# A change to a kernel

A Trainium2 kernel in raw Bass. Each change is traced through the code before it is run; then its result is given, and at the end why.

## The inputs

The reference program's inputs, by name, type and shape:

~~~text
L0_attn_x: float32 [2, 512, 256]
L0_attn_Wq: float32 [3, 256, 256]
L0_attn_Wk: float32 [3, 256, 256]
L0_attn_Wv: float32 [3, 256, 256]
L0_attn_fc_w: float32 [256, 256]
L0_attn_fc_b: float32 [256]
L0_ffn_W_up: float32 [1024, 256]
L0_ffn_W_gate: float32 [1024, 256]
L0_ffn_W_down: float32 [256, 1024]
L1_attn_W_Q: float32 [16, 256, 128]
L1_attn_W_K: float32 [16, 256, 128]
L1_attn_W_V: float32 [16, 256, 128]
L1_attn_W_O: float32 [16, 128, 256]
L1_attn_b_Q: float32 [16, 128]
L1_attn_b_K: float32 [16, 128]
L1_attn_b_V: float32 [16, 128]
L1_attn_b_O: float32 [256]
L1_ffn_weight: float32 [256, 256]
L1_ffn_bias: float32 [256]
~~~

## The kernel

This version passes the check below. Parts that the changes do not touch are left out, as marked.

~~~python
from contextlib import ExitStack
import concourse.bass as bass
from concourse import mybir
F32 = mybir.dt.float32
F32R = mybir.dt.float32r
BF16 = mybir.dt.bfloat16
ALU = mybir.AluOpType
ACT = mybir.ActivationFunctionType
AX = mybir.AxisListType
RADD = bass.bass_isa.ReduceOp.add
P = 128
D = 256
KD = D // P
HALVES = 2
SEQ = 512
CT = SEQ // P
TILES = HALVES * CT
EPS = 1e-5
H0 = 3
WARM = 8
DE = 1024
ECH = DE // P
FFN_STEPS = HALVES * ECH
QUAD = P // CT
MOVED = 10
STORES = 16 * 2
LOADS = 16 * CT
H1 = 16
DH = 128
PAIRS = H1 // 2
WINDOWS = 2 * H1
QSCALE = float(1.0 / (DH ** 0.5))
MASKED = 1e30
HIGHEST = 3.0e38
W_COLS = KD * 2 * DH
PACK = 4 * W_COLS
BIASES = 6
QMAX = 127.0
QMIN = -128.0
ROUND = 1.5 * 2.0 ** 23
def build(nc, x, wq0, wk0, wv0, fcT, fcb, wupT, wgateT, wdownT, pack1, bias_all, bo1, qw, qb, out):
    ctx = ExitStack()
    with ctx:
        def sb(name, shape, dt=F32, where=ctx):
            return where.enter_context(nc.sbuf_tensor(name, shape, dt))
        def sem(name):
            return ctx.enter_context(nc.semaphore(name))
        X = sb("X", [P, TILES, D])
        XN = sb("XN", [P, CT, D])
# ... lines 50 to 72 left out
        stage = sb("stage", [P, PACK])
        W_hi0 = sb("W_hi0", [P, 3, KD, 2 * DH], F32R)
        W_lo0 = sb("W_lo0", [P, 3, KD, 2 * DH], F32R)
        WO_hi0 = sb("WO_hi0", [P, 2, D], F32R)
        WO_lo0 = sb("WO_lo0", [P, 2, D], F32R)
# ... lines 78 to 110 left out
        BT = [sb(f"BT{i}", [P, MOVED, P], F32, memb) for i in range(2)]
        MV = [sb(f"MV{i}", [P, MOVED, P], F32, memb) for i in range(2)]
        memb.close()
        XQ1 = sb("XQ1", [P, CT, D])
        XQ2 = sb("XQ2", [P, CT, D])
        XQ_b = sb("XQ_b", [P, TILES, D], BF16)
        XQT = sb("XQT", [P, TILES, KD, P], BF16)
        OUT = sb("OUT", [P, TILES, D])
        Q_hi = sb("Q_hi", [P, 2, SEQ], F32R)
        Q_lo = sb("Q_lo", [P, 2, SEQ], F32R)
        K_hi = sb("K_hi", [P, 2, SEQ], F32R)
        K_lo = sb("K_lo", [P, 2, SEQ], F32R)
        V_hi = sb("V_hi", [P, TILES, 2 * DH], F32R)
        V_lo = sb("V_lo", [P, TILES, 2 * DH], F32R)
        SM = sb("SM", [P, 2, SEQ])
        PR = sb("PR", [P, CT, SEQ])
        PT_hi = [sb(f"PT_hi{i}", [P, CT, SEQ], F32R) for i in range(2)]
        PT_lo = [sb(f"PT_lo{i}", [P, CT, SEQ], F32R) for i in range(2)]
        memf = ExitStack()
        SIL = sb("SIL", [P, 3, SEQ], F32, memf)
        HID = sb("HID", [P, 3, SEQ], F32, memf)
        HID_hi = sb("HID_hi", [P, 3, SEQ], F32R, memf)
        HID_lo = sb("HID_lo", [P, 3, SEQ], F32R, memf)
        memf.close()
        Z_hi = [sb(f"Z_hi{i}", [P, 2, SEQ], F32R) for i in range(2)]
        Z_lo = [sb(f"Z_lo{i}", [P, 2, SEQ], F32R) for i in range(2)]
        nmax1 = sb("nmax1", [P, CT])
        sum1 = sb("sum1", [P, CT])
        rec1 = sb("rec1", [P, CT])
        xam = sb("xam", [P, TILES])
        xs = sb("xs", [P, TILES])
        xinv = sb("xinv", [P, TILES])
        W_hi = [W_hi0, sb("W_hi1", [P, 3, KD, 2 * DH], F32R)]
        W_lo = [W_lo0, sb("W_lo1", [P, 3, KD, 2 * DH], F32R)]
        WO_hi = [WO_hi0, sb("WO_hi1", [P, 2, D], F32R)]
        WO_lo = [WO_lo0, sb("WO_lo1", [P, 2, D], F32R)]
        turned_dram = nc.dram_tensor("turned_dram", (2, P, MOVED, P), F32, kind="Internal").ap()
        bank = [ctx.enter_context(nc.psum_tensor(f"bank{i}", [P, 512], F32)) for i in range(8)]
# ... lines 149 to 174 left out
        pj_psum, pj_hi, pj_lo = sem("pj_psum"), sem("pj_hi"), sem("pj_lo")
# ... lines 176 to 181 left out
        z_psum, z_hi, z_free = sem("z_psum"), sem("z_hi"), sem("z_free")
        o_psum, o_free = sem("o_psum"), sem("o_free")
        q_absmax, q_scale, q_inv, q_clip, q_round = (
            sem(n) for n in ("q_absmax", "q_scale", "q_inv", "q_clip", "q_round"))
        q_ready, qt_psum, qt_done, y_psum = (sem(n) for n in ("q_ready", "qt_psum", "qt_done", "y_psum"))
        y_scaled, y_weighted = sem("y_scaled"), sem("y_weighted")
        y_product = sem("y_product")
        y_done = sem("y_done")
        block = ctx.enter_context(nc.Block())
        def steps(text):
            return [(step[0], int(step[1])) for step in text.split()]
        FIRST_MOVED, LAST_MOVED = 0, WINDOWS - 7
        STEADY_PE = (steps("S0 O0 S1 Q0 S2 K1 S3 B0 V2"),
                     steps("S0 Q0 S1 O0 S2 K1 S3 B0 V2"))
        STEADY_ACT = (steps("W2 S0 C3 C2 Q0 S1 C1 C0 S2 K1 B0 S3"),
                      steps("W2 S0 C3 C2 Q0 S1 C1 C0 S2 K1 B0 S3"))
        STEADY_DVE = (steps("S0 U3 W2 S1 Q0 S2 O0 G0 G1 G2 R0 K1 S3 B0 G3 R1 U0 U1 U2"),
                      steps("S0 U3 W2 S1 Q0 S2 O0 G0 G1 G2 R0 K1 S3 B0 G3 R1 U0 U1 U2"))
        EVEN_PE = steps("T0 T1 S0 O0 T2 T3 S1 Q0 S2 O1 K1 A0 S3 V2")
        EVEN_ACT = steps("T0 T1 W2 S0 T2 T3 S1 Q0 S2 K1 A0 S3")
        EVEN_DVE = steps("T0 T1 S0 W2 O0 T2 T3 S1 Q0 S2 O1 R0 K1 S3 A0 R1")
        ODD_PE = steps("T0 T1 S0 Q0 T2 T3 S1 S2 K1 A0 S3 V2")
        ODD_ACT = steps("T0 T1 W2 S0 Q0 T2 T3 S1 S2 K1 A0 S3")
        PE_ORDER = {w: STEADY_PE[w % 2] for w in range(1, LAST_MOVED + 1)} | {
            0: steps("S0 S1 Q0 S2 K1 S3 V2"),
            WINDOWS - 6: steps("T0 T1 S0 O0 S1 T2 T3 Q0 S2 K1 B0 S3 V2 A0"),
            WINDOWS - 5: EVEN_PE,
            WINDOWS - 4: EVEN_PE,
            WINDOWS - 3: ODD_PE,
            WINDOWS - 2: steps("T0 T1 S0 S1 O0 S2 T2 T3 S3 O1"),
            WINDOWS - 1: steps("T0 T1 B0 T2 A0 T3 O0 A1 O1 I0 I1")}
        ACT_ORDER = {w: STEADY_ACT[w % 2] for w in range(1, LAST_MOVED + 1)} | {
            0: steps("W2 S0 S1 Q0 S2 K1 S3"),
            WINDOWS - 6: steps("W2 T0 T1 S0 C3 C2 C1 C0 S1 T2 Q0 S2 T3 K1 B0 S3 A0"),
            WINDOWS - 5: EVEN_ACT,
            WINDOWS - 4: EVEN_ACT,
            WINDOWS - 3: ODD_ACT,
            WINDOWS - 2: steps("T0 T1 S0 S1 T2 S2 T3 W2 S3"),
            WINDOWS - 1: steps("T0 T1 B0 T2 A0 T3 A1 X0 I0 I1")}
        DVE_ORDER = {w: STEADY_DVE[w % 2] for w in range(1, LAST_MOVED)} | {
            0: steps("U3 S0 W2 S1 Q0 S2 R0 K1 S3 R1 U0 U1 U2"),
            LAST_MOVED: steps("S0 U3 W2 S1 Q0 S2 O0 G0 G1 G2 R0 K1 S3 B0 G3 R1"),
            WINDOWS - 6: steps("S0 W2 T0 T1 O0 S1 G3 T2 Q0 S2 T3 R0 K1 B0 S3 R1 A0"),
            WINDOWS - 5: EVEN_DVE,
            WINDOWS - 4: steps("T0 T1 S0 W2 O0 T2 T3 S1 L0 Q0 S2 O1 L1 R0 K1 S3 A0 R1 L2"),
            WINDOWS - 3: steps("T0 T1 S0 W2 N0 Q0 T2 T3 S1 N1 S2 R0 K1 N2 S3 A0 R1 N3"),
            WINDOWS - 2: steps("T0 T1 S0 S1 X0 S2 T2 R0 T3 W2 S3 O0 R1 X1 X2 O1"),
            WINDOWS - 1: steps("T0 T1 B0 T2 A0 T3 X3 O0")}
        ORDERS = {"pe": PE_ORDER, "act": ACT_ORDER, "dve": DVE_ORDER}
        HALF_OF = [b for _ in range(PAIRS - 2) for b in range(HALVES)] + [0, 0, 1, 1]
        PAIR_OF = [p for p in range(PAIRS - 2) for _ in range(HALVES)] + [PAIRS - 2, PAIRS - 1] * 2
        FIRST_GROUP = [PAIR_OF.index(p) for p in range(PAIRS)]
        def place(w):
            return PAIR_OF[w // 2], HALF_OF[w // 2], w % 2
        def loads_v(w):
            return w % 2 == 0 and w // 2 + 1 in FIRST_GROUP[1:]
        def loads_k(w):
            return w % 2 == 1 and (w + 3) // 2 in FIRST_GROUP[1:]
        def loads_o(w):
            if w == WINDOWS - 6:
                return PAIRS - 1
            return PAIR_OF[(w + 1) // 2] if w % 2 == 1 and (w + 1) // 2 in FIRST_GROUP[1:PAIRS - 1] else 0
        def s_bank(w, c):
            return bank[2 + c] if by_dma(w) and by_dma(w - 1) else bank[2 + c % 2]
        def by_dma(w):
            return FIRST_MOVED <= w <= LAST_MOVED
        def moved_blocks(c):
            return slice((0, 1, 3, 6)[c], (1, 3, 6, MOVED)[c])
        def moved_windows(w):
            return max(0, min(w, LAST_MOVED + 1) - FIRST_MOVED)
        def turns(w):
            return CT * (w - moved_windows(w))
        def out_part(w, c):
            if w > LAST_MOVED + 2:
                return w // 2 - (w < WINDOWS - 1), c
            if w == LAST_MOVED + 2:
                return w // 2 - 1, c
            return (w - 3) // 2 if w % 2 else (w - 4) // 2, 1 - w % 2
        def window_work(engine, w):
            for kind, c in ORDERS[engine][w]:
                if w <= 2 and kind == "O":
                    continue
                yield kind, c
        LN_BANKS = {0: (0, 1), 1: (0, 1), 2: (0, 1), 3: (0, 1), 4: (0, 1), 5: (6, 7)}
        GF_USES = 2 * H0
        def y_use(s, j):
            return GF_USES + (j if s == 0 else 2 + 6 * (s - 1) + CT + j)
        def v_use(s, m):
            return GF_USES + 2 + 6 * s + m
        def pj0_bank(use):
            return bank[3 + use % 3]
        QUANTISED = ((0, CT), (CT, CT + 2), (CT + 2, TILES))
        Y_BANKS = (1, 0, 1, 0, 2, 1, 3, 0)
        def q_bank(t, n=1):
            k = (0, 1, 6, 4)[t // 2]
            return bank[k][:].bitcast(BF16)[:, t % 2 * D:(t % 2 + n) * D]
        GROUPS = ((0, CT), (CT, CT + 2), (CT + 2, TILES))
        def out_bank(g, r):
            last_groups = {WINDOWS // 2 - 2: 0, WINDOWS // 2 - 1: 5}
            return bank[last_groups.get(g, 7) if r == 1 else 7]
        def split_mm(pe, dst, a_hi, a_lo, b_hi, b_lo, first, last, share=False):
            pe.matmul(dst, a_hi, b_hi, start=first, stop=False, skip_group_check=share)
            pe.matmul(dst, a_hi, b_lo, start=False, stop=False, skip_group_check=share)
            return pe.matmul(dst, a_lo, b_hi, start=False, stop=last, skip_group_check=share)
        def half_cols(b, c=0, n=CT):
            return slice(b * SEQ + c * P, b * SEQ + (c + n) * P)
        @block.sync
        def _(sp):
# ... lines 290 to 293 left out
            for h in range(H0):
                sp.dma_start(Wv_sb[:, KD * h:KD * (h + 1), :],
                             wv0[h].rearrange("(k p) e -> p k e", p=P)).then_inc(ld_v0[h], 16)
            sp.dma_start(X[:, CT:TILES, :], x[1].rearrange("(c p) d -> p c d", p=P)).then_inc(ld_x[1], 16)
            for dst, row in ((fcb_bc, fcb), (bo_bc, bo1), (qb_bc, qb)):
                sp.dma_start(dst[:], row.rearrange("(a d) -> a d", a=1).to_broadcast([P, D])).then_inc(ld_bias, 16)
# ... lines 300 to 305 left out
            def load_part(p, part):
                cols = slice(part * W_COLS, (part + 1) * W_COLS)
                sp.dma_start(stage[:, cols], pack1[p][:, cols]).then_inc(ld_pack[part], 16)
# ... lines 309 to 346 left out
            for ready, count, t0, t1 in stores:
                sp.wait_ge(ready, count)
                rows = slice(t0 % CT * P, (t0 % CT + t1 - t0) * P)
                sp.dma_start(out[t0 // CT, rows, :].rearrange("(c p) d -> p c d", p=P),
                             OUT[:, t0:t1, :]).then_inc(st_out, 16)
            sp.wait_ge(st_out, 16 * len(stores))
        @block.tensor
        def _(pe):
            def layernorm_turn(k):
                b = k % 2
                b0, b1 = LN_BANKS[k]
                for c in range(CT):
                    pe.wait_ge(ln_norm, CT * k + c + 1)
                    for j, bk in enumerate((b0, b1)):
                        mm = pe.transpose(bank[bk][:, c * P:(c + 1) * P], XN[:, c, j * P:(j + 1) * P], ident[:])
                mm.then_inc(xt_psum, 1)
# ... lines 363 to 386 left out
            def int8_weights():
                pe.wait_ge(qw_diag, 1)
                for j in range(KD):
                    mm = pe.matmul(bank[6][:, j * P:(j + 1) * P], ones[:], diag[:, j, :], start=True, stop=True)
                mm.then_inc(qw_psum, 1)
                pe.wait_ge(qw_diag, 2)
                turned = bank[7][:].bitcast(BF16)
                for o in range(KD):
                    for d in range(KD):
                        mm = pe.transpose(turned[:, d * D + o * P:d * D + (o + 1) * P],
                                          wq_b[:, o, d * P:(d + 1) * P], ident_b[:])
                mm.then_inc(qw_psum, 1)
            def project_y(s):
                b, h = divmod(s, H0)
                pe.wait_ge(xt_lo, 2 * (b + 1))
                for j in range(KD):
                    use = y_use(s, j)
                    pe.wait_ge(pj0_done, use - 2)
                    for k in range(KD):
                        mm = split_mm(pe, pj0_bank(use)[:], GF_hi[:, h, k, j * P:(j + 1) * P],
                                      GF_lo[:, h, k, j * P:(j + 1) * P], XT_hi[:, k, half_cols(b)],
                                      XT_lo[:, k, half_cols(b)], k == 0, k == KD - 1)
                    mm.then_inc(pj0_psum, 1)
            def scores0(s, m):
                b, h = divmod(s, H0)
                i = CT * s + m
                if i >= 3:
                    pe.wait_ge(s0_exp, i - 2)
                if i == 2 * CT:
                    pe.wait_ge(xt_lo, 4)
                for k in range(KD):
                    mm = split_mm(pe, bank[i % 3][:], XT_hi[:, k, half_cols(b, m, 1)], XT_lo[:, k, half_cols(b, m, 1)],
                                  Y_hi[:, k, :], Y_lo[:, k, :], k == 0, k == KD - 1)
                mm.then_inc(s0_psum, 1)
            def values0(s, m):
                b, h = divmod(s, H0)
                use = v_use(s, m)
                pe.wait_ge(pj0_done, use - 2)
                for k in range(KD):
                    mm = split_mm(pe, pj0_bank(use)[:, 0:D], XT_hi[:, k, half_cols(b, m, 1)],
                                  XT_lo[:, k, half_cols(b, m, 1)], GF_hi[:, H0 + h, k, :], GF_lo[:, H0 + h, k, :],
                                  k == 0, k == KD - 1)
                mm.then_inc(pj0_psum, 1)
# ... lines 430 to 503 left out
            def project_qk(w, which):
                p, b, h = place(w)
                if 3 * w + which >= 2:
                    pe.wait_ge(pj_lo, 3 * w + which - 1)
                for k in range(KD):
                    cols = slice(h * DH, (h + 1) * DH)
                    mm = split_mm(pe, bank[(3 * w + which) % 2][:], W_hi[p % 2][:, which, k, cols],
                                  W_lo[p % 2][:, which, k, cols], XT_hi[:, k, half_cols(b)],
                                  XT_lo[:, k, half_cols(b)], k == 0, k == KD - 1)
                mm.then_inc(pj_psum, 1)
            def project_v(w):
                p, b, part = place(w)
                pe.wait_ge(pj_lo, 3 * w + 1)
                for i in range(2):
                    c = 2 * part + i
                    for k in range(KD):
                        mm = split_mm(pe, bank[(3 * w + 2) % 2][:, i * 2 * DH:(i + 1) * 2 * DH],
                                      XT_hi[:, k, half_cols(b, c, 1)], XT_lo[:, k, half_cols(b, c, 1)],
                                      W_hi[p % 2][:, 2, k, :], W_lo[p % 2][:, 2, k, :], k == 0, k == KD - 1)
                mm.then_inc(pj_psum, 1)
            def scores(w, c):
# ... lines 525 to 532 left out
                dst = s_bank(w, c)
                cols = slice(c * P, (c + 1) * P)
                pe.matmul(dst[:, 0:n], Q_hi[:, slot, cols], K_hi[:, slot, 0:n], start=True, stop=False)
                pe.matmul(dst[:, 0:n], Q_hi[:, slot, cols], K_lo[:, slot, 0:n], start=False, stop=False)
                pe.matmul(dst[:, 0:n], Q_lo[:, slot, cols], K_hi[:, slot, 0:n], start=False,
                          stop=True).then_inc(s_psum, 1)
            def turn(w, c):
                pe.wait_ge(p_norm, 4 * w + c + 1)
                if turns(w) > 0 or c > 1:
                    pe.wait_ge(t_free, turns(w) + c - 1)
                for j in range(c + 1):
                    mm = pe.transpose(bank[4 + c % 2][:, j * P:(j + 1) * P], PR[:, c, j * P:(j + 1) * P], ident[:])
                mm.then_inc(t_psum, 1)
            def attend(w):
                g, h = divmod(w, 2)
                if by_dma(w):
                    pe.wait_ge(mv_lo, CT * moved_windows(w + 1))
                else:
                    pe.wait_ge(t_free, turns(w + 1))
                pe.wait_ge(z_free, w + 1)
                if h == 0:
                    pe.wait_ge(pj_lo, 6 * (g + 1))
                for j in range(CT):
                    q0 = j * P
                    v = (slice(None), CT * (g % 2) + j, slice(h * DH, (h + 1) * DH))
                    mm = split_mm(pe, bank[6][:, q0:SEQ], V_hi[v], V_lo[v], PT_hi[w % 2][:, j, q0:SEQ],
                                  PT_lo[w % 2][:, j, q0:SEQ],
                                  j == 0, j == CT - 1, share=True)
                mm.then_inc(z_psum, 1)
            def attend_half(r):
                w = WINDOWS - 1
                g, h = divmod(w, 2)
                pe.wait_ge(t_free, turns(w) + 2 + 2 * r)
                for j in range(2 * r + 2):
                    cols = slice(max(2 * r, j) * P, 2 * (r + 1) * P)
                    v = (slice(None), CT * (g % 2) + j, slice(h * DH, (h + 1) * DH))
                    mm = split_mm(pe, bank[2 + r][:, cols], V_hi[v], V_lo[v], PT_hi[w % 2][:, j, cols],
                                  PT_lo[w % 2][:, j, cols],
                                  j == 0, j == 2 * r + 1, share=True)
                mm.then_inc(z_psum, 1)
            def project_out(g, r):
                p = PAIR_OF[g]
                if r == 0:
                    pe.wait_ge(wb_dve, p + 1)
                    pe.wait_ge(wb_pool, p + 1)
                    pe.wait_ge(z_free, 2 * g + 3)
                elif g == WINDOWS // 2 - 1:
                    pe.wait_ge(z_free, WINDOWS + 2)
                pe.wait_ge(o_free, 2 * g + r + (out_bank(g, r) is bank[7]))
                for i in range(2):
                    cols = slice((2 * r + i) * P, (2 * r + i + 1) * P)
                    for h in range(2):
                        mm = split_mm(pe, out_bank(g, r)[:, i * D:(i + 1) * D], Z_hi[g % 2][:, h, cols], Z_lo[g % 2][:, h, cols],
                                      WO_hi[p % 2][:, h, :], WO_lo[p % 2][:, h, :], h == 0, h == 1)
                mm.then_inc(o_psum, 1)
            def int8_turn(t0, t1):
                for t in range(t0, t1):
                    pe.wait_ge(q_ready, t + 1)
                    for k in range(KD):
                        mm = pe.transpose(q_bank(t)[:, k * P:(k + 1) * P], XQ_b[:, t, k * P:(k + 1) * P], ident_b[:])
                    mm.then_inc(qt_psum, 1)
            def int8_product(t0, t1):
                for t in range(t0, t1):
                    pe.wait_ge(qt_done, CT if t < CT else t + 1)
                    if t >= 2:
                        pe.wait_ge(y_scaled, min(t - 1, CT))
                    for k in range(KD):
                        mm = pe.matmul(bank[Y_BANKS[t]][:, 0:D], XQT[:, t, k, :], wqT[:, k, :],
                                       start=(k == 0), stop=(k == KD - 1))
                    mm.then_inc(y_psum, 1)
            def window(w):
                p = PAIR_OF[w // 2]
                for kind, c in window_work("pe", w):
                    if kind == "T":
                        turn(w, c)
                    elif kind == "S":
                        scores(w + 1, c)
                    elif kind == "A" and w < WINDOWS - 1:
                        attend(w)
                    elif kind == "A":
                        attend_half(c)
                    elif kind == "B":
                        attend(w - 1)
                    elif kind == "V":
                        pe.wait_ge(wa_pool, 2 * PAIR_OF[w // 2 + 1] + 2)
                        project_v(w + 2)
                    elif kind == "O":
                        project_out(*out_part(w, c))
                    elif kind in "QK":
                        q = PAIR_OF[w // 2 + 1]
                        if kind == "K":
                            pe.wait_ge(wa_pool, 2 * q + 1)
                        else:
                            pe.wait_ge(wa_dve, q + 1)
                        if kind == "Q" and w == 0:
                            pe.wait_ge(z_free, 1)
                            pe.wait_ge(o_free, 1)
                        project_qk(w + 2, c)
                    elif kind == "I" and c == 0:
                        int8_turn(0, CT)
                    elif kind == "I":
                        int8_product(0, CT)
# ... lines 635 to 656 left out
        def _(act):
# ... lines 658 to 661 left out
            def layernorm_hi(k):
                b = k % 2
                act.wait_ge(xt_psum, k + 1)
                for j, bk in enumerate(LN_BANKS[k]):
                    act.copy(XT_hi[:, j, half_cols(b)], bank[bk][:]).then_inc(xt_hi, 1)
# ... lines 667 to 672 left out
            def y_hi(s):
                for j in range(KD):
                    use = y_use(s, j)
                    act.wait_ge(pj0_psum, use + 1)
                    act.copy(Y_hi[:, j, :], pj0_bank(use)[:]).then_inc(pj0_hi, 1)
            y_hi(0)
            for s in range(HALVES * H0):
                def exp0(m):
                    i = CT * s + m
                    act.wait_ge(s0_max, i + 1)
                    if s > 0:
                        act.wait_ge(e0_lo, CT * (s - 1) + m + 1)
                    act.activation(E0[:, m, :], bank[i % 3][:], ACT.Exp, bias=nmax0[:, m:m + 1], scale=1.0,
                                   accum_out=sum0[:, m:m + 1]).then_inc(s0_exp, 1)
                def e_hi(m):
                    act.wait_ge(s0_exp, CT * s + m + 1)
                    act.copy(E0_hi[:, m, :], E0[:, m, :]).then_inc(e0_hi, 1)
                def v_hi(m):
                    use = v_use(s, m)
                    act.wait_ge(pj0_psum, use + 1)
                    act.wait_ge(r0, CT * s + m + 1)
                    act.activation(V0_hi[:, m, :], pj0_bank(use)[:, 0:D], ACT.Copy,
                                   scale=rec0[:, m:m + 1]).then_inc(pj0_hi, 1)
# ... lines 696 to 717 left out
            def silu(q):
                act.wait_ge(up_psum, q + 1)
                if q >= 3:
                    act.wait_ge(prod_done, q - 2)
                act.activation(SIL[:, q % 3, :], bank[2 + q % 2][:], ACT.Silu, scale=tscale[:, 0:1]).then_inc(silu_done, 1)
            def hidden_hi(q):
                act.wait_ge(prod_done, q + 1)
                if q >= 3:
                    act.wait_ge(down_done, q - 2)
                act.copy(HID_hi[:, q % 3, :], HID[:, q % 3, :]).then_inc(hid_hi, 1)
# ... lines 728 to 735 left out
                if q == ECH - 2:
                    layernorm_hi(3)
                if q == FFN_STEPS - 2:
                    layernorm_hi(4)
            act.wait_ge(table_set, 1)
            act.activation(table[:], neg_half[:, 0:1], ACT.Exp)
            hidden_hi(FFN_STEPS - 1)
            def project_hi(w, which):
                p, b, h = place(w)
                act.wait_ge(pj_psum, 3 * w + which + 1)
                src = bank[(3 * w + which) % 2][:]
                if which == 2:
                    t0 = CT * (w // 2 % 2) + 2 * h
                    ins = act.copy(V_hi[:, t0:t0 + 2, :].rearrange("p t e -> p (t e)"), src)
                else:
                    dst = (Q_hi, K_hi)[which][:, w % 2, :]
                    ins = act.activation(dst, src, ACT.Identity, bias=bias1[:, p, 2 * which + h:2 * which + h + 1],
                                         scale=1.0)
                ins.then_inc(pj_hi, 1)
            def exp1(w, c):
                act.wait_ge(s_max, 4 * w + c + 1)
                act.activation(PR[:, c, 0:(c + 1) * P], SM[:, c % 2, 0:(c + 1) * P], ACT.Exp,
                               bias=nmax1[:, c:c + 1], scale=-1.0, accum_out=sum1[:, c:c + 1]).then_inc(s_exp, 1)
            def probs_hi(w, c):
                act.wait_ge(t_psum, turns(w) + c + 1)
                act.copy(PT_hi[w % 2][:, 0:c + 1, c * P:(c + 1) * P],
                         bank[4 + c % 2][:, 0:(c + 1) * P].rearrange("p (j q) -> p j q", q=P)).then_inc(pt_hi, 1)
            def moved_hi(w, c):
                if c == CT - 1:
                    act.wait_ge(moved[w % 2], LOADS * ((w - FIRST_MOVED) // 2 + 1))
                act.copy(PT_hi[w % 2][:, 0:c + 1, c * P:(c + 1) * P], MV[w % 2][:, moved_blocks(c), :]).then_inc(mv_hi, 1)
            def z_high(w):
                p, b, h = place(w)
                g = w // 2
                act.wait_ge(z_psum, w + 1)
                act.activation(Z_hi[g % 2][:, h, :], bank[6][:], ACT.Identity, bias=bias1[:, p, 4 + h:5 + h],
                               scale=1.0).then_inc(z_hi, 1)
            def z_high_half(r):
                p, b, h = place(WINDOWS - 1)
                g = WINDOWS // 2 - 1
                cols = slice(2 * r * P, 2 * (r + 1) * P)
                act.wait_ge(z_psum, WINDOWS + r)
                act.activation(Z_hi[g % 2][:, h, cols], bank[2 + r][:, cols], ACT.Identity, bias=bias1[:, p, 4 + h:5 + h],
                               scale=1.0).then_inc(z_hi, 1)
            def quantised(g):
                t0, t1 = QUANTISED[g]
                act.wait_ge(q_round, g + 1)
                for t in range(t0, t1, 2):
                    act.activation(XQ_b[:, t:t + 2, :], XQ2[:, t % CT:t % CT + 2, :], ACT.Copy, bias=-ROUND,
                                   scale=1.0).then_inc(q_ready, 2)
            def int8_turned(g):
                for t in range(*QUANTISED[g], 2):
                    act.wait_ge(qt_psum, t + 2)
                    act.copy(XQT[:, t:t + 2, :, :].rearrange("p t k n -> p (t k n)"), q_bank(t, 2)).then_inc(qt_done, 2)
# ... lines 790 to 798 left out
            def scale_tokens():
                act.wait_ge(q_scale, 1)
                for t in range(CT):
                    act.wait_ge(y_psum, t + 1)
                    act.activation(OUT[:, t, :], bank[Y_BANKS[t]][:, 0:D], ACT.Copy,
                                   scale=xs[:, t:t + 1]).then_inc(y_scaled, 1)
            def window(w):
                p = PAIR_OF[w // 2]
                for kind, c in window_work("act", w):
                    if kind == "T":
                        probs_hi(w, c)
                    elif kind == "S":
                        exp1(w + 1, c)
                    elif kind == "A" and w < WINDOWS - 1:
                        z_high(w)
                    elif kind == "C":
                        moved_hi(w - 1, c)
                    elif kind == "A":
                        z_high_half(c)
                    elif kind == "B":
                        z_high(w - 1)
                    elif kind in "QK":
                        project_hi(w + 2, c)
                    elif kind == "W":
                        if w == 0:
                            layernorm_hi(5)
                        project_hi(w + 1, c)
                    elif kind == "X":
                        quantised(0)
                    elif kind == "I" and c == 0:
                        int8_turned(0)
                    elif kind == "I":
                        scale_tokens()
            for w in range(WINDOWS):
# ... lines 833 to 837 left out
        def _(pool):
# ... lines 839 to 849 left out
            def rstd(k, c0=0, c1=CT):
                pool.wait_ge(ln_var, k + 1 + (c0 > 0))
                pool.tensor_tensor(ln_rs[:, c0:c1], ln_ve[:, c0:c1], neg_half[:, c0:c1], ALU.pow).then_inc(ln_rstd, 1)
            def add_bias(k, bias, c0=0, c1=CT):
                b = k % 2
                pool.wait_ge(ln_norm, CT * k + c1)
                for c in range(c0, c1):
                    t = CT * b + c
                    pool.tensor_tensor(X[:, t, :], X[:, t, :], bias[:], ALU.add).then_inc(x_biased, 1)
# ... lines 859 to 862 left out
            for s in range(HALVES * H0):
# ... lines 864 to 868 left out
                if s == 1:
                    add_bias(1, fcb_bc)
                    pool.wait_ge(t_abs, 3)
                    nc.gpsimd.partition_all_reduce(w_sum[:], w_abs[:], P, RADD).then_inc(t_sum, 1)
            def split_a(p, i):
                pool.wait_ge(wa_hi, 3 * p + i + 1)
                pool.tensor_tensor(W_lo[p % 2][:, i, :, :].rearrange("p k e -> p (k e)"),
                                   stage[:, i * W_COLS:(i + 1) * W_COLS],
                                   W_hi[p % 2][:, i, :, :].rearrange("p k e -> p (k e)"), ALU.subtract).then_inc(wa_pool, 1)
            def split_b(p):
                pool.wait_ge(wb_dve, p + 1)
                pool.tensor_tensor(WO_lo[p % 2][:].rearrange("p h o -> p (h o)"), stage[:, 3 * W_COLS:4 * W_COLS],
                                   WO_hi[p % 2][:].rearrange("p h o -> p (h o)"), ALU.subtract).then_inc(wb_pool, 1)
            for q in range(FFN_STEPS):
# ... lines 883 to 889 left out
                if q in (4, 5):
                    split_a(0, q - 3)
                if q == ECH + 3:
                    rstd(4)
                if q >= FFN_STEPS - CT:
                    add_bias(4, bo_bc, q - FFN_STEPS + CT, q - FFN_STEPS + CT + 1)
            def normalise(w, part):
                pool.wait_ge(s_rec, 2 * w + part + 1)
                if part == 0:
                    pool.tensor_tensor(PR[:, 0, 0:P], PR[:, 0, 0:P], rec1[:, 0:1].to_broadcast([P, P]),
                                       ALU.mult).then_inc(p_norm, 1)
                    for c in range(1, CT - 1):
                        pool.tensor_scalar(PR[:, c, 0:(c + 1) * P], PR[:, c, 0:(c + 1) * P], rec1[:, c:c + 1], 1.0,
                                           ALU.mult, ALU.mult).then_inc(p_norm, 1)
                else:
                    pool.tensor_tensor(PR[:, CT - 1, 0:P], PR[:, CT - 1, 0:P],
                                       rec1[:, CT - 1:CT].to_broadcast([P, P]), ALU.mult)
                    pool.tensor_scalar(PR[:, CT - 1, P:SEQ], PR[:, CT - 1, P:SEQ], rec1[:, CT - 1:CT], 1.0,
                                       ALU.mult, ALU.mult).then_inc(p_norm, 1)
            def moved_low(w):
                for c in reversed(range(CT)):
                    pool.wait_ge(mv_hi, CT * moved_windows(w) + CT - c)
                    pool.tensor_tensor(PT_lo[w % 2][:, 0:c + 1, c * P:(c + 1) * P], MV[w % 2][:, moved_blocks(c), :],
                                       PT_hi[w % 2][:, 0:c + 1, c * P:(c + 1) * P], ALU.subtract).then_inc(mv_lo, 1)
            def window(w):
                if by_dma(w - 1):
                    moved_low(w - 1)
                if loads_v(w):
                    split_a(PAIR_OF[(w + 2) // 2], 2)
                if loads_o(w):
                    split_b(loads_o(w))
                normalise(w + 1, 0)
                if loads_k(w):
                    split_a(PAIR_OF[(w + 3) // 2], 1)
                normalise(w + 1, 1)
                if w == WINDOWS - 4:
                    rstd(6)
            rstd(5)
            normalise(0, 0)
            normalise(0, 1)
            add_bias(5, bo_bc)
            split_b(0)
            for w in range(WINDOWS - 1):
                window(w)
            add_bias(6, qb_bc)
            rstd(7, 0, 2)
            rstd(7, 2, CT)
# ... lines 937 to 942 left out
        def _(dve):
            def ln_statistics(k, c0=0, c1=CT):
                b = k % 2
                for c in range(c0, c1):
                    dve.bn_stats(ln_st[:, c, :], X[:, CT * b + c, :]).then_inc(ln_stats, 1)
            def ln_variance(k, c0=0, c1=CT):
                dve.wait_ge(ln_stats, CT * k + c1)
                for c in range(c0, c1):
                    dve.bn_aggr(ln_mv[:, c, :], ln_st[:, c, :]).then_inc(ln_aggr, 1)
                dve.wait_ge(ln_aggr, CT * k + c1)
                dve.tensor_scalar(ln_ve[:, c0:c1], ln_mv[:, c0:c1, 1], EPS, None, ALU.add).then_inc(ln_var, 1)
            def ln_normalise(k, c0=0, c1=CT, part=0):
                b = k % 2
                dve.wait_ge(ln_rstd, k + 1 + part)
                for c in range(c0, c1):
                    dve.tensor_scalar(XN[:, c, :], X[:, CT * b + c, :], ln_mv[:, c, 0:1], ln_rs[:, c:c + 1],
                                      ALU.subtract, ALU.mult).then_inc(ln_norm, 1)
            def layernorm_lo(k, signals=(xt_lo, xt_lo)):
                b = k % 2
                for j, bk in enumerate(LN_BANKS[k]):
                    dve.wait_ge(xt_hi, 2 * k + j + 1)
                    dve.tensor_tensor(XT_lo[:, j, half_cols(b)], bank[bk][:], XT_hi[:, j, half_cols(b)],
                                      ALU.subtract).then_inc(signals[j], 1)
            def int8_weights(step):
# ... lines 967 to 969 left out
                elif step == 1:
# ... lines 971 to 974 left out
                    for k in range(KD):
                        last = dve.tensor_scalar(diag[:, k, :], ident[:], qws[:, k:k + 1], None, ALU.mult)
                    last.then_inc(qw_diag, 1)
                elif step == 2:
# ... lines 979 to 982 left out
                elif step == 3:
                    dve.wait_ge(qw_step, 5)
                    dve.tensor_scalar(qw_sb[:], qw_sb[:], QMIN, ROUND, ALU.max, ALU.add).then_inc(qw_step, 1)
                    dve.wait_ge(qw_step, 6)
                    dve.tensor_scalar(wq_b[:], qw_sb[:], ROUND, None, ALU.subtract).then_inc(qw_diag, 1)
                else:
                    dve.wait_ge(qw_psum, 1)
# ... lines 990 to 1013 left out
            def y_low(s):
                for j in range(KD):
                    use = y_use(s, j)
                    acts[0] += 1
                    dve.wait_ge(pj0_hi, acts[0])
                    dve.tensor_tensor(Y_lo[:, j, :], pj0_bank(use)[:], Y_hi[:, j, :],
                                      ALU.subtract).then_inc(pj0_done, 1)
            def max0(s, m):
                i = CT * s + m
                dve.wait_ge(s0_psum, i + 1)
                dve.tensor_reduce(nmax0[:, m:m + 1], bank[i % 3][:], AX.X, ALU.max, negate=True).then_inc(s0_max, 1)
            def after_exp0(s, m):
                i = CT * s + m
                dve.wait_ge(s0_exp, i + 1)
                dve.reciprocal(rec0[:, m:m + 1], sum0[:, m:m + 1]).then_inc(r0, 1)
            def v_low(s, m):
                use = v_use(s, m)
                acts[0] += 1
                dve.wait_ge(pj0_hi, acts[0])
                dve.scalar_tensor_tensor(V0_lo[:, m, :], pj0_bank(use)[:, 0:D], rec0[:, m:m + 1], V0_hi[:, m, :],
                                         ALU.mult, ALU.subtract).then_inc(pj0_done, 1)
            def ternary_abs(i):
                dve.wait_ge(ld_w[i], 16)
                dve.tensor_reduce(w_abs[:, i:i + 1], wraw[:, i, :], AX.X, ALU.add,
                                  apply_absolute_value=True).then_inc(t_abs, 1)
            def ternary_scales():
                dve.wait_ge(t_sum, 1)
                dve.tensor_scalar(tscale[:], w_sum[:], 1.0 / (DE * D), 1e-8, ALU.mult, ALU.add).then_inc(t_step, 1)
                dve.wait_ge(t_step, 1)
                dve.tensor_scalar(thalf[:], tscale[:], 0.5, None, ALU.mult)
                dve.tensor_scalar(tnhalf[:], tscale[:], -0.5, None, ALU.mult)
                dve.tensor_scalar(gdscale[:], tscale[:, 1:2], tscale[:, 2:3], None, ALU.mult).then_inc(t_step, 1)
            def ternary(i, dst):
                dve.wait_ge(t_step, 2)
                if i > 0:
                    dve.wait_ge(t_ready, i)
                dve.tensor_scalar(tneg[:], wraw[:, i, :], tnhalf[:, i:i + 1], None, ALU.is_lt).then_inc(t_neg, 1)
                dve.wait_ge(t_neg, i + 1)
                dve.scalar_tensor_tensor(dst, wraw[:, i, :], thalf[:, i:i + 1], tneg[:], ALU.is_gt,
                                         ALU.subtract).then_inc(t_ready, 1)
            def add_half(b, stage_no, scalar=None):
                if stage_no == 0:
                    dve.wait_ge(x_biased, CT * (b + 1))
# ... lines 1057 to 1120 left out
            def load_a(p, part):
                raw = stage[:, part * W_COLS:(part + 1) * W_COLS]
                high = W_hi[p % 2][:, part, :, :].rearrange("p k e -> p (k e)")
                low = W_lo[p % 2][:, part, :, :].rearrange("p k e -> p (k e)")
                dve.wait_ge(ld_pack[part], 16 * p + 16)
                if part == 0:
                    dve.tensor_scalar(high, raw, -QSCALE, None, ALU.mult).then_inc(wa_hi, 1)
                    dve.wait_ge(wa_hi, 3 * p + 1)
                    dve.scalar_tensor_tensor(low, raw, -QSCALE, high, ALU.mult, ALU.subtract).then_inc(wa_dve, 1)
                else:
                    dve.tensor_copy(high, raw).then_inc(wa_hi, 1)
            def scale_bias():
                dve.wait_ge(ld_bias1, 16)
                dve.tensor_scalar(bias1[:, :, 0:2], bias1[:, :, 0:2], -QSCALE, None, ALU.mult).then_inc(bias_ready, 1)
            def load_b(p):
                dve.wait_ge(ld_pack[3], 16 * p + 16)
                dve.tensor_copy(WO_hi[p % 2][:].rearrange("p h o -> p (h o)"),
                                stage[:, 3 * W_COLS:4 * W_COLS]).then_inc(wb_dve, 1)
# ... lines 1139 to 1166 left out
                if q == ECH + 3:
                    ln_variance(4)
                if q == ECH + 4:
                    dve.wait_ge(xt_psum, 4)
                    ln_normalise(4)
                if q == FFN_STEPS - 2:
                    layernorm_lo(4)
            def project_lo(w, which):
                p, b, h = place(w)
                dve.wait_ge(pj_hi, 3 * w + which + 1)
                src = bank[(3 * w + which) % 2][:]
                if which == 2:
                    t0 = CT * (w // 2 % 2) + 2 * h
                    low, high = (v[:, t0:t0 + 2, :].rearrange("p t e -> p (t e)") for v in (V_lo, V_hi))
                    ins = dve.tensor_tensor(low, src, high, ALU.subtract)
                else:
                    hi, lo = ((Q_hi, Q_lo), (K_hi, K_lo))[which]
                    ins = dve.scalar_tensor_tensor(lo[:, w % 2, :], src, bias1[:, p, 2 * which + h:2 * which + h + 1],
                                                   hi[:, w % 2, :], ALU.add, ALU.subtract)
                ins.then_inc(pj_lo, 1)
            def max1(w, c):
                dve.wait_ge(masks, 1)
                dve.wait_ge(s_psum, 4 * w + c + 1)
                if not (isinstance(w, int) and w == 0 and c < 2):
                    dve.wait_ge(s_exp, 4 * w + c - 1)
                n = (c + 1) * P
                dve.tensor_tensor_reduce(SM[:, c % 2, 0:n], s_bank(w, c)[:, 0:n], causal[:, SEQ - n:SEQ], 1.0,
                                         HIGHEST, ALU.add, ALU.min, nmax1[:, c:c + 1]).then_inc(s_max, 1)
            def recip1(w, part):
                c0, c1 = ((0, CT - 1), (CT - 1, CT))[part]
                dve.wait_ge(s_exp, 4 * w + c1)
                dve.reciprocal(rec1[:, c0:c1], sum1[:, c0:c1]).then_inc(s_rec, 1)
            def probs_lo(w, c):
                dve.wait_ge(pt_hi, turns(w) + c + 1)
                dve.tensor_tensor(PT_lo[w % 2][:, 0:c + 1, c * P:(c + 1) * P],
                                  bank[4 + c % 2][:, 0:(c + 1) * P].rearrange("p (j q) -> p j q", q=P),
                                  PT_hi[w % 2][:, 0:c + 1, c * P:(c + 1) * P], ALU.subtract).then_inc(t_free, 1)
            def turn_blocks(w, c):
                dve.wait_ge(p_norm, 4 * w + c + 1)
                if c == 0 and w >= FIRST_MOVED + 2:
                    dve.wait_ge(stored[w % 2], STORES * ((w - FIRST_MOVED) // 2))
                dve.transpose(BT[w % 2][:, moved_blocks(c), :],
                              PR[:, c, 0:(c + 1) * P].rearrange("p (j q) -> p j q", q=P)).then_inc(bt_done, 1)
            def z_low(w):
                p, b, h = place(w)
                g = w // 2
                dve.wait_ge(z_hi, w + 1)
                dve.scalar_tensor_tensor(Z_lo[g % 2][:, h, :], bank[6][:], bias1[:, p, 4 + h:5 + h], Z_hi[g % 2][:, h, :], ALU.add,
                                         ALU.subtract).then_inc(z_free, 1)
            def z_low_half(r):
                p, b, h = place(WINDOWS - 1)
                g = WINDOWS // 2 - 1
                cols = slice(2 * r * P, 2 * (r + 1) * P)
                dve.wait_ge(z_hi, WINDOWS + r)
                dve.scalar_tensor_tensor(Z_lo[g % 2][:, h, cols], bank[2 + r][:, cols], bias1[:, p, 4 + h:5 + h],
                                         Z_hi[g % 2][:, h, cols], ALU.add, ALU.subtract).then_inc(z_free, 1)
            def add_out(g, r):
                dve.wait_ge(o_psum, 2 * g + r + 1)
                rows = X[:, CT * HALF_OF[g] + 2 * r:CT * HALF_OF[g] + 2 * r + 2, :].rearrange("p t d -> p (t d)")
                dve.tensor_tensor(rows, out_bank(g, r)[:], rows, ALU.add).then_inc(o_free, 1)
# ... lines 1227 to 1245 left out
            def token_absmax(g):
                t0, t1 = GROUPS[g]
                dve.wait_ge(ln_norm, CT * 6 + t1)
                dve.tensor_reduce(xam[:, t0:t1], XN[:, t0 % CT:t0 % CT + t1 - t0, :], AX.X, ALU.max,
                                  apply_absolute_value=True).then_inc(q_absmax, 1)
            def token_scale(g):
                t0, t1 = GROUPS[g]
                dve.wait_ge(q_absmax, g + 1)
                dve.tensor_scalar(xs[:, t0:t1], xam[:, t0:t1], 1.0 / QMAX, 1e-12, ALU.mult, ALU.max).then_inc(q_scale, 1)
            def token_inverse(g):
                t0, t1 = GROUPS[g]
                dve.wait_ge(q_scale, g + 1)
                dve.reciprocal(xinv[:, t0:t1], xs[:, t0:t1]).then_inc(q_inv, 1)
            def clip_above(g):
                dve.wait_ge(q_inv, g + 1)
                if g == 1:
                    dve.wait_ge(q_round, 1)
                for t in range(*GROUPS[g]):
                    c = t % CT
                    last = dve.tensor_scalar(XQ1[:, c, :], XN[:, c, :], xinv[:, t:t + 1], QMAX, ALU.mult, ALU.min)
                last.then_inc(q_clip, 1)
            def clip_below(g):
                t0, t1 = GROUPS[g]
                c = slice(t0 % CT, t0 % CT + t1 - t0)
                dve.wait_ge(q_clip, g + 1)
                if g == 1:
                    dve.wait_ge(q_ready, CT)
                dve.tensor_scalar(XQ2[:, c, :], XQ1[:, c, :], QMIN, ROUND, ALU.max, ALU.add).then_inc(q_round, 1)
            def dequantise(g):
                for t in range(*GROUPS[g]):
                    dve.wait_ge(y_psum, t + 1)
                    dve.scalar_tensor_tensor(OUT[:, t, :], bank[Y_BANKS[t]][:, 0:D], xs[:, t:t + 1], ws_bc[:],
                                             ALU.mult, ALU.mult).then_inc(y_product, 1)
            def finish(g):
                for t in range(*GROUPS[g]):
                    dve.wait_ge(*((y_weighted, t + 1) if t < CT else (y_product, t + 1 - CT)))
                    dve.wait_ge(x_biased, 2 * TILES + t + 1)
                    dve.tensor_tensor(OUT[:, t, :], OUT[:, t, :], X[:, t, :], ALU.add).then_inc(y_done, 1)
            b0_quantise = (token_absmax, token_scale, token_inverse, clip_above, clip_below)
            def window(w):
                for kind, c in window_work("dve", w):
                    if kind == "T":
                        probs_lo(w, c)
                    elif kind == "S":
                        max1(w + 1, c)
                        if c == 1 and w == 0:
                            load_b(0)
                    elif kind == "R":
                        recip1(w + 1, c)
                    elif kind == "U":
                        turn_blocks(w + 1 if c < CT - 1 else w, c)
                    elif kind == "A" and w < WINDOWS - 1:
                        z_low(w)
                    elif kind == "A":
                        z_low_half(c)
                    elif kind == "B":
                        z_low(w - 1)
                    elif kind == "O":
                        if w == 3:
                            dve.wait_ge(x_biased, 2 * TILES)
                        add_out(*out_part(w, c))
                    elif kind in "QK":
                        project_lo(w + 2, c)
                    elif kind == "W":
                        if w == 0:
                            layernorm_lo(5, (z_free, o_free))
                        project_lo(w + 1, c)
                    elif kind == "L" and c < 2:
                        dve.wait_ge(o_free, WINDOWS - 4 + c)
                        ln_statistics(6, 2 * c, 2 * c + 2)
                    elif kind == "L":
                        ln_variance(6)
                    elif kind == "N":
                        ln_normalise(6, c, c + 1)
                    elif kind == "G" and c < 3 and loads_k(w):
                        load_a(PAIR_OF[(w + 3) // 2], c)
                    elif kind == "G" and c == 3 and loads_o(w):
                        load_b(loads_o(w))
                    elif kind == "X":
                        b0_quantise[c](0)
# ... lines 1326 to 1353 left out
def kernel(**inputs):
# ... lines 1355 to 1357 left out
    def arr(name):
        return np.ascontiguousarray(inputs[name])
    def by_pair(w):
        w = w.reshape(PAIRS, 2, KD, P, DH).transpose(0, 3, 2, 1, 4)
        return w.reshape(PAIRS, P, W_COLS)
# ... lines 1363 to 1377 left out
    aps = [nc.dram_tensor(n, a.shape, mybir.dt.from_np(a.dtype), kind="ExternalInput").ap() for n, a in arrays.items()]
    out = nc.dram_tensor("out", (HALVES, SEQ, D), F32, kind="ExternalOutput").ap()
# ... lines 1380 to 1382 left out
~~~

## The check

Each version is built for the chip and then run in the instruction-level simulator with its race detector on. The run must end, and the outputs must be finite and agree with the reference within bounds. A version can fail by a data race, a semaphore race, a deadlock, NaN or inf, wrong values, a read of memory that it has not written, or a refusal by the build. The simulator fills memory that was never written with NaN and refuses most reads of bytes that still belong to an earlier tile. The race detector takes semaphore waits and drains, with what follows from them, as order. Queue order serves between TensorE's matmuls and transposes, except in the row-tile case below; on another engine it does not order a compute instruction's write after an earlier compute instruction's read, whatever the distance. It also counts as data races, when nothing orders them, two engines on one PSUM bank and 32-partition quadrant, reads included; two matmuls from different row tiles of one tiling mode into one bank and quadrant; and two Pool instructions in which different Q7 cores both read or both write the same 16 partitions, the cores being counted from each operand's start partition. A wait on an engine's compute instruction covers its earlier compute instructions. Most reads of SBUF or PSUM bytes last written under another tensor's name are refused, padding included.

## Change 1, to the kernel above

~~~diff
--- before.py
+++ after.py
@@ -22,6 +22,7 @@
 ECH = DE // P
 FFN_STEPS = HALVES * ECH
 QUAD = P // CT
+V_GROUPS = 3
 MOVED = 10
 STORES = 16 * 2
 LOADS = 16 * CT
@@ -120,8 +121,8 @@
         Q_lo = sb("Q_lo", [P, 2, SEQ], F32R)
         K_hi = sb("K_hi", [P, 2, SEQ], F32R)
         K_lo = sb("K_lo", [P, 2, SEQ], F32R)
-        V_hi = sb("V_hi", [P, TILES, 2 * DH], F32R)
-        V_lo = sb("V_lo", [P, TILES, 2 * DH], F32R)
+        V_hi = sb("V_hi", [P, V_GROUPS * CT, 2 * DH], F32R)
+        V_lo = sb("V_lo", [P, V_GROUPS * CT, 2 * DH], F32R)
         SM = sb("SM", [P, 2, SEQ])
         PR = sb("PR", [P, CT, SEQ])
         PT_hi = [sb(f"PT_hi{i}", [P, CT, SEQ], F32R) for i in range(2)]
@@ -191,12 +192,12 @@
         def steps(text):
             return [(step[0], int(step[1])) for step in text.split()]
         FIRST_MOVED, LAST_MOVED = 0, WINDOWS - 7
-        STEADY_PE = (steps("S0 O0 S1 Q0 S2 K1 S3 B0 V2"),
-                     steps("S0 Q0 S1 O0 S2 K1 S3 B0 V2"))
-        STEADY_ACT = (steps("W2 S0 C3 C2 Q0 S1 C1 C0 S2 K1 B0 S3"),
-                      steps("W2 S0 C3 C2 Q0 S1 C1 C0 S2 K1 B0 S3"))
-        STEADY_DVE = (steps("S0 U3 W2 S1 Q0 S2 O0 G0 G1 G2 R0 K1 S3 B0 G3 R1 U0 U1 U2"),
-                      steps("S0 U3 W2 S1 Q0 S2 O0 G0 G1 G2 R0 K1 S3 B0 G3 R1 U0 U1 U2"))
+        STEADY_PE = (steps("S0 Q0 S1 O0 S2 K1 S3 V2 B0"),
+                     steps("S0 Q0 S1 O0 S2 K1 S3 V2 B0"))
+        STEADY_ACT = (steps("C3 S0 C2 Q0 S1 C1 C0 S2 K1 S3 V2 B0"),
+                      steps("C3 S0 C2 Q0 S1 C1 C0 S2 K1 S3 V2 B0"))
+        STEADY_DVE = (steps("S0 U3 S1 Q0 S2 O0 G0 G1 G2 G3 R0 S3 K1 U0 U1 R1 U2 V2 B0"),
+                      steps("S0 U3 S1 Q0 S2 O0 G0 G1 G2 G3 R0 S3 K1 U0 U1 R1 U2 V2 B0"))
         EVEN_PE = steps("T0 T1 S0 O0 T2 T3 S1 Q0 S2 O1 K1 A0 S3 V2")
         EVEN_ACT = steps("T0 T1 W2 S0 T2 T3 S1 Q0 S2 K1 A0 S3")
         EVEN_DVE = steps("T0 T1 S0 W2 O0 T2 T3 S1 Q0 S2 O1 R0 K1 S3 A0 R1")
@@ -211,17 +212,17 @@
             WINDOWS - 2: steps("T0 T1 S0 S1 O0 S2 T2 T3 S3 O1"),
             WINDOWS - 1: steps("T0 T1 B0 T2 A0 T3 O0 A1 O1 I0 I1")}
         ACT_ORDER = {w: STEADY_ACT[w % 2] for w in range(1, LAST_MOVED + 1)} | {
-            0: steps("W2 S0 S1 Q0 S2 K1 S3"),
-            WINDOWS - 6: steps("W2 T0 T1 S0 C3 C2 C1 C0 S1 T2 Q0 S2 T3 K1 B0 S3 A0"),
+            0: steps("W2 S0 S1 Q0 S2 K1 S3 V2"),
+            WINDOWS - 6: steps("T0 T1 S0 C3 C2 C1 C0 S1 T2 Q0 S2 T3 K1 B0 S3 A0"),
             WINDOWS - 5: EVEN_ACT,
             WINDOWS - 4: EVEN_ACT,
             WINDOWS - 3: ODD_ACT,
             WINDOWS - 2: steps("T0 T1 S0 S1 T2 S2 T3 W2 S3"),
             WINDOWS - 1: steps("T0 T1 B0 T2 A0 T3 A1 X0 I0 I1")}
         DVE_ORDER = {w: STEADY_DVE[w % 2] for w in range(1, LAST_MOVED)} | {
-            0: steps("U3 S0 W2 S1 Q0 S2 R0 K1 S3 R1 U0 U1 U2"),
-            LAST_MOVED: steps("S0 U3 W2 S1 Q0 S2 O0 G0 G1 G2 R0 K1 S3 B0 G3 R1"),
-            WINDOWS - 6: steps("S0 W2 T0 T1 O0 S1 G3 T2 Q0 S2 T3 R0 K1 B0 S3 R1 A0"),
+            0: steps("U3 S0 W2 S1 Q0 S2 R0 S3 K1 U0 U1 R1 U2 V2"),
+            LAST_MOVED: steps("S0 U3 S1 Q0 S2 O0 G0 G1 G2 G3 R0 S3 K1 R1 V2 B0"),
+            WINDOWS - 6: steps("S0 T0 T1 O0 S1 G3 T2 Q0 S2 T3 R0 K1 B0 S3 R1 A0"),
             WINDOWS - 5: EVEN_DVE,
             WINDOWS - 4: steps("T0 T1 S0 W2 O0 T2 T3 S1 L0 Q0 S2 O1 L1 R0 K1 S3 A0 R1 L2"),
             WINDOWS - 3: steps("T0 T1 S0 W2 N0 Q0 T2 T3 S1 N1 S2 R0 K1 N2 S3 A0 R1 N3"),
@@ -554,7 +555,7 @@
                     pe.wait_ge(pj_lo, 6 * (g + 1))
                 for j in range(CT):
                     q0 = j * P
-                    v = (slice(None), CT * (g % 2) + j, slice(h * DH, (h + 1) * DH))
+                    v = (slice(None), CT * (g % V_GROUPS) + j, slice(h * DH, (h + 1) * DH))
                     mm = split_mm(pe, bank[6][:, q0:SEQ], V_hi[v], V_lo[v], PT_hi[w % 2][:, j, q0:SEQ],
                                   PT_lo[w % 2][:, j, q0:SEQ],
                                   j == 0, j == CT - 1, share=True)
@@ -565,7 +566,7 @@
                 pe.wait_ge(t_free, turns(w) + 2 + 2 * r)
                 for j in range(2 * r + 2):
                     cols = slice(max(2 * r, j) * P, 2 * (r + 1) * P)
-                    v = (slice(None), CT * (g % 2) + j, slice(h * DH, (h + 1) * DH))
+                    v = (slice(None), CT * (g % V_GROUPS) + j, slice(h * DH, (h + 1) * DH))
                     mm = split_mm(pe, bank[2 + r][:, cols], V_hi[v], V_lo[v], PT_hi[w % 2][:, j, cols],
                                   PT_lo[w % 2][:, j, cols],
                                   j == 0, j == 2 * r + 1, share=True)
@@ -745,7 +746,7 @@
                 act.wait_ge(pj_psum, 3 * w + which + 1)
                 src = bank[(3 * w + which) % 2][:]
                 if which == 2:
-                    t0 = CT * (w // 2 % 2) + 2 * h
+                    t0 = CT * (w // 2 % V_GROUPS) + 2 * h
                     ins = act.copy(V_hi[:, t0:t0 + 2, :].rearrange("p t e -> p (t e)"), src)
                 else:
                     dst = (Q_hi, K_hi)[which][:, w % 2, :]
@@ -817,7 +818,7 @@
                         z_high_half(c)
                     elif kind == "B":
                         z_high(w - 1)
-                    elif kind in "QK":
+                    elif kind in "QKV":
                         project_hi(w + 2, c)
                     elif kind == "W":
                         if w == 0:
@@ -914,14 +915,14 @@
             def window(w):
                 if by_dma(w - 1):
                     moved_low(w - 1)
-                if loads_v(w):
-                    split_a(PAIR_OF[(w + 2) // 2], 2)
+                if loads_k(w):
+                    split_a(PAIR_OF[(w + 3) // 2], 1)
                 if loads_o(w):
                     split_b(loads_o(w))
                 normalise(w + 1, 0)
+                normalise(w + 1, 1)
                 if loads_k(w):
-                    split_a(PAIR_OF[(w + 3) // 2], 1)
-                normalise(w + 1, 1)
+                    split_a(PAIR_OF[(w + 3) // 2], 2)
                 if w == WINDOWS - 4:
                     rstd(6)
             rstd(5)
@@ -1176,7 +1177,7 @@
                 dve.wait_ge(pj_hi, 3 * w + which + 1)
                 src = bank[(3 * w + which) % 2][:]
                 if which == 2:
-                    t0 = CT * (w // 2 % 2) + 2 * h
+                    t0 = CT * (w // 2 % V_GROUPS) + 2 * h
                     low, high = (v[:, t0:t0 + 2, :].rearrange("p t e -> p (t e)") for v in (V_lo, V_hi))
                     ins = dve.tensor_tensor(low, src, high, ALU.subtract)
                 else:
@@ -1304,7 +1305,7 @@
                         if w == 3:
                             dve.wait_ge(x_biased, 2 * TILES)
                         add_out(*out_part(w, c))
-                    elif kind in "QK":
+                    elif kind in "QKV":
                         project_lo(w + 2, c)
                     elif kind == "W":
                         if w == 0:
~~~

### Trace

1. Hunks in order.
- `V_GROUPS = 3` is new.
- `V_hi` and `V_lo` grow from 8 to 12 tiles of 256 fp32, from 8 KiB to 12 KiB each per partition.
- Steady PE, ACT and DVE lists: V work joins the same window as Q and K, before B. C3 precedes S0 on ACT. On DVE, G3 moves up, S3 precedes K1, and R1 falls among the U steps.
- Window 0 gains V2 on ACT and DVE. Window 26 loses W2 on both. Window 25 has its own DVE list.
- `attend` and `attend_half` index V by `g % V_GROUPS`, and so do `project_hi` and `project_lo`.
- ACT and DVE accept kind V as `project_hi/lo(w + 2, c)`.
- Pool: `split_a(...,1)` moves before `normalise(w + 1, 0)`. `split_a(...,2)` moves from the next even window to the end of the `loads_k` window.

2. Are all V projections evacuated exactly once, in index order? The index is 3w+which.
- Window 0: W2 is index 5 (V of 1), then Q 6, K 7, V 8.
- Window 1: 9, 10, 11. Window 25: 81, 82, 83.
- Window 26: Q 84, K 85, and no W. Window 27: W2 is `project_hi(28, 2)`, 86, then Q 87.
- PE emits V(28) in window 26, so that is consistent.

No index is skipped or repeated. DVE keeps the same order, so `pj_hi` and `pj_lo` counts still name the intended instruction.

3. Banks 0 and 1. Index n waits for `pj_lo` of n-1, which is index n-2 evacuated.
- In window w, Q waits for 3w+5 (K of w+1, previous window).
- K waits for 3w+6 (V of w+1, now done by DVE's V2 in window w-1).
- V waits for 3w+7 (Q of w+2, DVE's Q0 in this window, ahead of its V2).

DVE reads only after ACT's `pj_hi`, so the two readers never share the bank unordered.

4. V slots. V2 in window w writes group (w+2)//2, slot modulo 3.
- Window 0: group 1, slot 1. Window 2: group 2, slot 2. Window 4: group 3, slot 0.
- Slot 0 held group 0, read by `attend(0)` and `attend(1)` in windows 1 and 2. ACT's B0 in window 2 waited for `z_psum` 2, before window 4.
- In general, for even w the old readers end at `attend(w-3)`, in window w-2. ACT waited for it there.

Two slots would not do: `attend(w-1)` now follows V2, and for even w it reads group w/2-1, sharing parity with the written group. Three close this. DVE's `V_lo` write follows `pj_hi`, so it inherits the order. Windows 29 and 30 write group 15, slot 0; the old group 12 finished in window 26.

5. V read before written? `attend` with h == 0 waits for `pj_lo` 6(g+1).
- Group 0 in window 1: 6, met by W2 of window 0.
- Group 13 in window 26: 84, met by V2 of window 25 even with W2 gone.
- Group 14 in window 28: 90, index 89, W2 of window 28 before A0.

The highest tile index is 11, inside 12.

6. Pool weight splits. `FIRST_GROUP` is 0, 2, 4, 6, 8, 10, 12, 13, so `loads_k` holds at w = 1, 5, 9, 13, 17, 21, 23.
- The order of `wa_pool` stays part 1, part 2 for each pair, so thresholds 2q+1 and 2q+2 keep their meaning.
- PE window 2 needs 4, supplied by the end of Pool window 1. Window 24 needs 16, supplied by window 23.
- Overwriting pair 5's buffer with pair 7 in window 23: the last reader was `project_v(23)` in window 21. DVE's V2 there waited for its evacuation before `load_a`, and Pool's `wa_hi` wait carries that order.

7. Does Pool's earlier `split_a(p, 1)` deadlock? It waits for `wa_hi` from G1. On DVE, G1 follows S0 U3 S1 Q0 S2 O0. U3 needs `p_norm` 4w+4 from Pool's previous window. O0 in odd windows needs `z_free` w, from B0 of window w-1, where z_low(w-2) gives w. None needs this window's normalisation. Pool's leading `moved_low` needs C3..C0, all before ACT S2. The chain advances.

8. Steady DVE and ACT waits. R0 needs ACT's S2. DVE S3 needs PE's S3, which follows PE K1, whose needs were met in step 3. ACT K1 precedes ACT S3 and does not wait for DVE K1. U0 and U1 need only `normalise(w+1, 0)`; R1 then lets part 1 go. DVE V2 needs ACT V2, after ACT S3, whose `s_max` came earlier on DVE. B0 on PE waits for `mv_lo` 4w and `z_free` w. No cycle appears.

9. PR, rec1 and sum1. `exp1(w+1, 0..2)` overwrites PR parts read by U0..U2 in window w-1, and its `s_max` wait covers them. Part 3 follows DVE S3, after U3. `recip1` R0 rewrites rec1 after U2's `p_norm` wait of the previous window. R1 follows U3's wait for `normalise(w, 1)`. The order survives with R1 between U1 and U2.

10. PT buffers, with C3 now first. `moved_hi(w-1)` overwrites what `attend(w-3)` read. ACT's B0 in window w-1 waited for `z_psum` w-1, covering `attend(w-2)` and earlier matmuls. C3's `moved` wait depends on U3 of DVE window w-1, so it does not need the S0 now behind it. `PT_lo` follows through `mv_hi`.

11. G3 is earlier. `load_b(2)` in window 7 overwrites the buffer of pair 0, last read by group 1, r 1 in window 6. `add_out` of window 6 waited for `o_psum`, ahead of G3. Z buffers: `z_high(w-1)` waits for an attend issued after window w-1's O step, and the last reader of group g-2 was that step or an earlier one. The last `load_b(7)`, window 26, is unchanged.

12. Window 0 and XT. `project_v(2)` reads the second half after PE's Q0 waits for `z_free` 1 and `o_free` 1, signalled by `layernorm_lo(5, ...)`. DVE's W2 is before Q0, so that is reachable. Could window 26 collide on banks 4 and 5? T0 waits for `p_norm` 105, after DVE finished every score of windows 25 and 26.

13. Space grows by 8 KiB. Lines 50 to 72 and 78 to 110 hold allocations not printed, so no total can be formed. The printed late tensors keep their order. BT and MV take 20 KiB against the 24 KiB of XQ1 to OUT placed before Q, so enlarging V behind them does not touch that printed overlay. The waits at the head of `scores`, `weights_between` and part of the sync queue are also left out. No printed increment is reordered within its own semaphore.

14. No fault is found. The riskiest new access is ACT's V write ahead of `attend(w-1)`. It is closed by `w // 2 % V_GROUPS` together with the earlier `act.wait_ge(z_psum, w + 1)`. The remaining doubt is the unseen space total. The forecast is a pass.

Verdict before the run: it passes the check (chance of passing: 83 in 100).

### Result

The version passed the check.

## Why change 1 passed

A near version failed with a data race:

~~~text
RaceCondition: Single-core race (core 0)
WRITE(V_hi) without proper synchronization with prior op READ(V_hi) which is PE instruction #1172, but this WRITE is only synchronized with PE instructions through #1170.
Prior Instruction I-1845 :  PE Matmult out=[dt.float32@bank6_set:[[512, 128], [1, 512]]] in=[dt.float32r@PT_lo1_set:[[2048, 128], [1, 512]], dt.float32r@V_hi_set+128:[[2048, 128], [1, 128]]] start_tensor_calc=False stop_tensor_calc=False tile_size=(128, 128) tile_position=(0, 0) 
Current Instruction I-4625 : ACT TensorCopy wait:S[pj_psum]>=15 out=[dt.float32r@V_hi_set:[[2048, 128], [1, 512]]] in=[dt.float32@bank0_set:[[512, 128], [1, 512]]]  update:S[pj_hi]++1
~~~

From that version to this one:

~~~diff
--- before.py
+++ after.py
@@ -23,4 +23,5 @@
 FFN_STEPS = HALVES * ECH
 QUAD = P // CT
+V_GROUPS = 3
 MOVED = 10
 STORES = 16 * 2
@@ -121,6 +122,6 @@
         K_hi = sb("K_hi", [P, 2, SEQ], F32R)
         K_lo = sb("K_lo", [P, 2, SEQ], F32R)
-        V_hi = sb("V_hi", [P, TILES, 2 * DH], F32R)
-        V_lo = sb("V_lo", [P, TILES, 2 * DH], F32R)
+        V_hi = sb("V_hi", [P, V_GROUPS * CT, 2 * DH], F32R)
+        V_lo = sb("V_lo", [P, V_GROUPS * CT, 2 * DH], F32R)
         SM = sb("SM", [P, 2, SEQ])
         PR = sb("PR", [P, CT, SEQ])
@@ -555,5 +556,5 @@
                 for j in range(CT):
                     q0 = j * P
-                    v = (slice(None), CT * (g % 2) + j, slice(h * DH, (h + 1) * DH))
+                    v = (slice(None), CT * (g % V_GROUPS) + j, slice(h * DH, (h + 1) * DH))
                     mm = split_mm(pe, bank[6][:, q0:SEQ], V_hi[v], V_lo[v], PT_hi[w % 2][:, j, q0:SEQ],
                                   PT_lo[w % 2][:, j, q0:SEQ],
@@ -566,5 +567,5 @@
                 for j in range(2 * r + 2):
                     cols = slice(max(2 * r, j) * P, 2 * (r + 1) * P)
-                    v = (slice(None), CT * (g % 2) + j, slice(h * DH, (h + 1) * DH))
+                    v = (slice(None), CT * (g % V_GROUPS) + j, slice(h * DH, (h + 1) * DH))
                     mm = split_mm(pe, bank[2 + r][:, cols], V_hi[v], V_lo[v], PT_hi[w % 2][:, j, cols],
                                   PT_lo[w % 2][:, j, cols],
@@ -746,5 +747,5 @@
                 src = bank[(3 * w + which) % 2][:]
                 if which == 2:
-                    t0 = CT * (w // 2 % 2) + 2 * h
+                    t0 = CT * (w // 2 % V_GROUPS) + 2 * h
                     ins = act.copy(V_hi[:, t0:t0 + 2, :].rearrange("p t e -> p (t e)"), src)
                 else:
@@ -1177,5 +1178,5 @@
                 src = bank[(3 * w + which) % 2][:]
                 if which == 2:
-                    t0 = CT * (w // 2 % 2) + 2 * h
+                    t0 = CT * (w // 2 % V_GROUPS) + 2 * h
                     low, high = (v[:, t0:t0 + 2, :].rearrange("p t e -> p (t e)") for v in (V_lo, V_hi))
                     ins = dve.tensor_tensor(low, src, high, ALU.subtract)
~~~

The place that could most easily break is the V buffer. The steady lists now run V2 before B0, so in window 2 the V projection of window 4 (group 2) is evacuated without a wait for `attend(1)`, which still reads group 0.

The near version indexed by `w // 2 % 2`, so group 2 took slot 0. Its message fits: `wait:S[pj_psum]>=15` is 3*4 + 2 + 1, the `V_hi` copy of window 4, half 0. The prior read, through `PT_lo1` and `V_hi_set+128`, is likely `attend(1)` with j = 0. PE raises `pj_psum` to 15 before issuing that attend, so the wait cannot cover the read: PE is synchronised only through #1170, and the read is #1172. The deciding rule comes from the message and the check: a write over another engine's read needs a wait that covers that read.

With `t0 = CT * (w // 2 % V_GROUPS) + 2 * h`, group 2 takes slot 2. Slot 0 is next written in window 4 for group 3, after ACT's `z_high(1)` waited for `z_psum` 2 in window 2. `attend` reads with the same modulo, and the tensors hold 12 tiles. The `V_lo` write follows `pj_hi`, so it inherits that order.

On a chip. No chip run of this version is shown, and a pass in the simulator leaves that open.

The trace in hindsight. Step 4 decided it, and named the very conflict that the near version's message shows: with two slots, the group written and the group still read share parity, hence a slot.

Step 12 is false in "after DVE finished every score of windows 25 and 26". `p_norm` 105 comes from `normalise(26, 0)`, which needs only `recip1(26, 0)`, hence `s_exp` 4*26 + 3 = 107, parts 0 to 2. DVE's R0 precedes S3 in window 25, so part 3 of window 26 may be pending. It is harmless: `s_bank(26, 3)` is bank 3, while the banks 4 and 5 scores of window 25 are finished.

Step 8 is too strong in "U0 and U1 need only `normalise(w+1, 0)`". From window 1 on, U0 runs `turn_blocks(w + 1, 0)`, which also waits for `stored[w % 2]` (with its own w). That wait asks for the stores of window w-1's blocks, whose last transpose is U3 of DVE window w-1, so it does not need this window's later steps on DVE. The sync code that issues the stores is not printed, and the pass shows that no deadlock arose.

Step 13 left the space total open because allocations are not printed. The pass settles that it fits. The unprinted waits at the head of `scores` also raised no fault.

To carry over. When an evacuation step is moved ahead of the matmuls that still read an older group of the same rotating buffer, count the groups live at that write, and find the wait that covers the last reader of the reused slot.
